# A change to a kernel

A Trainium2 kernel in Tile for eight cores. Each change is traced through the code before it is run; then its result is given, and at the end why.

## The inputs

From the reference program:

~~~python
kernel_name = 'mk_metaformer_d1_conv_nhwc128_9d13c5'
~~~

The reference program's inputs, by name, type and shape, before any split over the cores:

~~~text
x: bfloat16 [4, 256, 128, 128]
L0_conv_wq: bfloat16 [256, 256]
L0_conv_wk: bfloat16 [256, 256]
L0_conv_wv: bfloat16 [256, 256]
L0_conv_wo: bfloat16 [256, 256]
L0_conv_rq: bfloat16 [16, 16, 128, 128]
L0_conv_rk: bfloat16 [16, 16, 128, 128]
L0_conv_rv: bfloat16 [16, 16, 128, 128]
L0_conv_Gq: bfloat16 [16, 1, 1, 1]
L0_conv_Gk: bfloat16 [16, 1, 1, 1]
L0_conv_Gv1: bfloat16 [16, 1, 1, 1]
L0_conv_Gv2: bfloat16 [16, 1, 1, 1]
L0_ffn_gate_w: bfloat16 [64, 128]
L0_ffn_gate_b: bfloat16 [64]
L0_ffn_weight1: bfloat16 [64, 129, 512]
L0_ffn_weight2: bfloat16 [64, 513, 128]
~~~

## The kernel

This version passes the check below. Parts that the changes do not touch are left out, as marked.

~~~python
import concourse.bass as bass
from concourse import mybir
from concourse.masks import make_identity
dt = mybir.dt
AF = mybir.ActivationFunctionType
ALU = mybir.AluOpType
AX = mybir.AxisListType
GROUPS = [list(range(8))]
CORES = ("core_a", "core_b", "hbm")
def input_shard_spec():
    return {
        "x": (None, None, CORES, None),
        "L0_conv_rq": (None, CORES, None, None),
        "L0_conv_rk": (None, CORES, None, None),
        "L0_conv_rv": (None, CORES, None, None),
        "L0_conv_Gq": (CORES, None, None, None),
        "L0_conv_Gk": (CORES, None, None, None),
        "L0_ffn_weight1": (CORES, None, None),
        "L0_ffn_weight2": (CORES, None, None),
    }
def kernel(tc, ins, outs):
    nc = tc.nc
# ... lines 23 to 25 left out
    ACT, DVE, POOL, PE, SP = nc.scalar, nc.vector, nc.gpsimd, nc.tensor, nc.sync
    rcq = [[nc.dram_tensor(f"rcq{u}_{h}", [8, 2, 16, 1024], bf16) for h in range(2)] for u in range(8)]
    rcvv = [nc.dram_tensor(f"rcvv{u}", [8, 128, 384], bf16) for u in range(8)]
    abd = [nc.dram_tensor(f"abd{k}", [4, 8, 32, 512], bf16) for k in range(8)]
    crd = [nc.dram_tensor(f"crd{n}", [8, 128, 20], f32) for n in range(4)]
    ord_ = {J: nc.dram_tensor(f"ord{J}", [8, 8 * J, 128], f32) for J in (1, 3)}
    def coll(stream, out_ap, in_ap, rearrange=None, repeat=None, ns=15000, sizes=None):
        with tc.collective(replica_groups=GROUPS, shared_outs=[out_ap], sems=1, stream=stream) as cc:
            (recv,) = cc.sems
            inc = cc.remote_dma_broadcast_einops(out_ap, in_ap, remote_sem=recv, rearrange=rearrange, repeat=repeat, sizes=sizes)
            cc.wait_inc(recv, inc, acquire=[out_ap], expected_ns=ns)
    from contextlib import ExitStack
    top = ExitStack()
    cst = top.enter_context(tc.sbuf_pool(name="cst", bufs=1))
    ident = cst.tile([128, 128], bf16, name="ident")
    make_identity(nc, ident[:])
    ACT.preload_act_table_set("natural_log_exp_and_others")
    main = ExitStack()
    big = main.enter_context(tc.sbuf_pool(name="big", bufs=1))
    wk = main.enter_context(tc.sbuf_pool(name="wk", bufs=1))
    ps = main.enter_context(tc.psum_pool(name="ps", bufs=1))
    def WK(tag, bufs, shape, dtype):
        return wk.tile(shape, dtype, tag=tag, bufs=bufs, name=tag)
    HOT = ("nb", "mx", "rz", "rzb", "m28", "df8", "var8", "rs8", "st8")
    def SM(shape, dtype, name):
        return wk.tile(shape, dtype, tag="sm_" + name, bufs=2 if name in HOT else 1, name=name)
    def MISC(shape, dtype, name):
        return ps.tile(shape, dtype, tag="misc", bufs=2, name=name)
    def ACC(name):
        return ps.tile([128, 512], f32, tag="acc", bufs=2, name=name)
    def XT(u, eng=None):
        n, gb = u // 2, u % 2
        xt = WK("xt", 1, [128, 2, 8, 128], bf16)
        (eng or ACT).dma_start(xt[:], x[n, :, :, :].rearrange("(k p) g j -> p k g j", p=128)[:, :, 8 * gb:8 * gb + 8, :])
        return xt
    xts = {0: XT(0, SP)}
    wT = {}
    for nm in ("wq", "wk", "wv", "wo"):
        raw = WK("xr", 1, [128, 2, 256], bf16)
        SP.dma_start(raw[:], ins["L0_conv_" + nm][:, :].rearrange("(m p) c -> p m c", p=128))
        wt = cst.tile([128, 2, 256], bf16, name=nm + "T")
        for kh in range(2):
            pt = MISC([128, 2, 128], bf16, "pt")
            for m in range(2):
                PE.transpose(pt[:, m, :], raw[:, m, kh * 128:(kh + 1) * 128], ident[:])
            if nm in ("wq", "wk"):
                for m in range(2):
                    DVE.tensor_copy(wt[:, kh, :].rearrange("p (h m d c) -> p h m d c", h=2, m=2, d=4)[:, :, m, :, :],
                                    pt[:, m, :].rearrange("p (d h c) -> p h d c", d=4, h=2))
            else:
                DVE.tensor_copy(wt[:, kh, :], pt[:].rearrange("p a b -> p (a b)"))
        wT[nm] = wt
    gv1 = cst.tile([128, 16], f32, name="gv1")
    gv1b = cst.tile([128, 16], bf16, name="gv1b")
    SP.dma_start(gv1b[:], ins["L0_conv_Gv1"][:, :, :, :].rearrange("a b c d -> (a b c d)").partition_broadcast(128))
    DVE.tensor_copy(gv1[:], gv1b[:])
    vs = big.tile([128, 8, 8, 48], bf16, name="vs")
    POOL.memset(vs[:, :, :, 16:32], 0.0)
    def ln_a(st, rows, eps):
        m2 = SM([128, rows], f32, f"m2{rows}")
        df = SM([128, rows], f32, f"df{rows}")
        var = SM([128, rows], f32, f"var{rows}")
        rs = SM([128, rows], f32, f"rs{rows}")
        DVE.tensor_tensor(m2[:], st[:, :, 1], st[:, :, 4], ALU.add)
        DVE.tensor_tensor(df[:], st[:, :, 1], st[:, :, 4], ALU.subtract)
        DVE.tensor_tensor(var[:], st[:, :, 2], st[:, :, 5], ALU.add)
        DVE.tensor_tensor(df[:], df[:], df[:], ALU.mult)
        DVE.tensor_scalar(df[:], df[:], 0.25, eps, op0=ALU.mult, op1=ALU.add)
        DVE.scalar_tensor_tensor(var[:], var[:], 1.0 / 128, df[:], op0=ALU.mult, op1=ALU.add)
        ACT.activation(rs[:], var[:], AF.Ln)
        ACT.activation(rs[:], rs[:], AF.Exp, scale=-0.5)
        return m2, rs
    def ln_b(p, neg):
        m2, rs = p
        if neg:
            DVE.scalar_tensor_tensor(m2[:], m2[:], -0.5, rs[:], op0=ALU.mult, op1=ALU.mult)
        else:
            DVE.tensor_scalar(m2[:], m2[:], 0.5, None, op0=ALU.mult)
    def ln_params(st, rows, eps, neg):
        p = ln_a(st, rows, eps)
        ln_b(p, neg)
        return p
    PS = {}
    def pre_stats(u, part):
        v3 = xts[u][:].rearrange("p k g j -> p (k g) j")
        if part == 0:
            PS[u] = dict(st=SM([128, 16, 6], f32, "st16"))
        st = PS[u]["st"]
        for r in range(8 * part, 8 * part + 8):
            DVE.bn_stats(st[:, r, :], v3[:, r, :])
        if part == 1:
            PS[u]["mr"] = ln_params(st, 16, 1e-6, False)
    def pre_apply(u, part):
        v3 = xts[u][:].rearrange("p k g j -> p (k g) j")
        mean, rs = PS[u]["mr"]
        for r in range(8 * part, 8 * part + 8):
            DVE.tensor_scalar(v3[:, r, :], v3[:, r, :], mean[:, r:r + 1], rs[:, r:r + 1], op0=ALU.subtract, op1=ALU.mult)
    def pre_conv(u, idx):
        h, qk, ck = idx // 4, idx // 2 % 2, idx % 2
        xt = xts[u]
        if idx % 4 == 0:
            PS[u]["qs"] = WK("qs", 2, [128, 2, 4, 8, 32], bf16)
        qs = PS[u]["qs"]
# ... lines 129 to 136 left out
    def pre_v(u, g2):
        xt = xts[u]
        pv = MISC([128, 2, 256], f32, "pv")
        for gg in range(2):
            for kh in range(2):
                PE.matmul(pv[:, gg, :], xt[:, kh, 2 * g2 + gg, :], wT["wv"][:, kh, :], start=kh == 0, stop=kh == 1)
        for gg in range(2):
            o = vs[:, :, 2 * g2 + gg, :].rearrange("w d (h c) -> w d h c", c=16)[:, :, 0:3:2, :]
            i0 = pv[:, gg, :].rearrange("w (d h c) -> w d h c", d=8, h=2)
            i1 = gv1[:].rearrange("w (d h) -> w d h", h=2).unsqueeze(3).to_broadcast([128, 8, 2, 16])
            DVE.tensor_tensor(o, i0, i1, ALU.mult)
    def pre_send(u):
        coll("v", rcvv[u][:, :, :], vs[:].rearrange("w d g c -> w d (g c)"), rearrange="R P S F -> S R P F")
    def pre_ln(u):
        for part in range(2):
            pre_stats(u, part)
        for part in range(2):
            pre_apply(u, part)
    def pre_all(u):
        pre_ln(u)
        for i in range(8):
            pre_conv(u, i)
        for i in range(4):
            pre_v(u, i)
        pre_send(u)
    pre_all(0)
    xts[1] = XT(1, SP)
    gsc_b = cst.tile([128, 2], bf16, name="gsc_b")
    gsc = cst.tile([128, 2], f32, name="gsc")
# ... lines 166 to 170 left out
    for k in range(2):
        t1 = big.tile([128, 4, 4, 8, 32], bf16, tag=f"T1_{k}", bufs=1, name=f"T1_{k}")
        t2 = big.tile([128, 2, 2, 4, 8, 32], bf16, tag=f"T2_{k}", bufs=1, name=f"T2_{k}")
# ... lines 174 to 176 left out
    Rh = [big.tile([128, 2, 32, 128], bf16, tag=f"R{h}", bufs=1, name=f"R{h}") for h in range(2)]
# ... lines 178 to 192 left out
    gv2b = cst.tile([128, 1], bf16, name="gv2b")
    gv2 = cst.tile([128, 1], f32, name="gv2")
    ACT.dma_start(gv2b[:], ins["L0_conv_Gv2"][:, 0, 0, :].unsqueeze(1).to_broadcast([16, 8, 1]))
    DVE.tensor_copy(gv2[:], gv2b[:])
    rvT = big.tile([128, 128, 48], bf16, name="rvT")
# ... lines 198 to 215 left out
    gwT = cst.tile([128, 64], bf16, name="gwT")
    gwr = cst.tile([64, 128], bf16, name="gwr")
# ... lines 218 to 221 left out
    gbb = cst.tile([128, 1], bf16, name="gbb")
    gb_ = cst.tile([128, 1], f32, name="gb_")
# ... lines 224 to 226 left out
    pm16 = cst.tile([128, 1], f32, name="pm16")
    POOL.memset(pm16[0:64, :], 0.0)
    POOL.memset(pm16[64:128, :], 16.0)
    vts, K1s, Es, ABs, lgs = {}, {}, {}, {}, {}
    def load_v(u):
        vt = big.tile([128, 8, 8, 48], bf16, tag="vt", bufs=1, name="vt")
        SP.dma_start(vt[:].rearrange("w s g c -> w s (g c)"), rcvv[u][:, :, :].rearrange("s w f -> w s f"))
        vts[u] = vt
    def loads(k):
# ... lines 236 to 238 left out
        K1 = big.tile([128, 8, 128], bf16, tag="K1", bufs=2, name="K1")
# ... lines 240 to 256 left out
    def k1copy(k):
        K1, K1r = K1s[k]
        DVE.tensor_copy(K1[:].rearrange("p g (a b) -> p a g b", a=4), K1r[:])
    nbs = {}
    def scores(k, jgb):
        h = k % 2
        T1, T2 = Tb[k % 2]
        K1 = K1s[k][0]
        if jgb == 0:
            Es[k] = big.tile([128, 8, 2, 16, 32], bf16, tag="E", bufs=3, name="E")
            nbs[k] = SM([128, 1], f32, "nb")
        E, nb = Es[k], nbs[k]
        sc = ps.tile([128, 2, 512], f32, tag="sc", bufs=2, name="sc")
        for g in range(8):
            for rt in range(2):
                r0 = 64 * rt
                PE.matmul(
                    sc[:, rt, :].rearrange("w (a b i g) -> w a b i g", a=4, b=4, i=4)[:, :, :, :, g],
                    K1[r0:r0 + 64, g, :],
                    T1[r0:r0 + 64, :, :, g, 4 * jgb:4 * jgb + 4].rearrange("p i a b -> p a b i"),
                    start=g == 0, stop=False, skip_group_check=True,
                )
        for jp in range(2):
            for jg in range(4):
                for rt in range(2):
                    r0 = 64 * rt
                    PE.matmul(
                        sc[:, rt, :].rearrange("w (a b i) -> w a b i", a=4, b=4)[:, 2 * jp:2 * jp + 2, jg, :],
                        Rh[h][r0:r0 + 64, jp, 4 * jgb + jg, :],
                        T2[r0:r0 + 64, jp, :, :, :, 4 * jgb + jg].rearrange("p a i g -> p a (i g)"),
                        start=False, stop=jp == 1 and jg == 3, skip_group_check=True,
                    )
        if jgb == 0:
            mx = SM([128, 1], f32, "mx")
            DVE.tensor_reduce(mx[:], sc[:].rearrange("w a b -> w (a b)"), axis=AX.X, op=ALU.max)
            DVE.tensor_scalar(nb[:], mx[:], -1.0 / 16, 12.0, op0=ALU.mult, op1=ALU.add)
        ACT.activation(E[:, jgb, :, :, :].rearrange("w a b c -> w (a b c)"), sc[:].rearrange("w a b -> w (a b)"),
                       AF.Exp, bias=nb[:], scale=1.0 / 16)
    rzs = {}
    def zsum(k):
        E = Es[k]
        rz = SM([128, 2, 32], f32, "rz")
        rzb = SM([128, 2, 32], bf16, "rzb")
        for rt in range(2):
            pz = ACC("pz")
            for jgb in range(8):
                PE.matmul(pz[:], ident[:], E[:, jgb, rt, :, :].rearrange("w a b -> w (a b)"), start=jgb == 0, stop=jgb == 7)
            DVE.tensor_reduce(rz[:, rt, :], pz[:].rearrange("w (a i) -> w i a", a=16), axis=AX.X, op=ALU.add)
        DVE.reciprocal(rz[:], rz[:])
        DVE.tensor_copy(rzb[:], rz[:])
        rzs[k] = rzb
    def norm(k, rt):
        E = Es[k]
        DVE.tensor_tensor(E[:, :, rt, :, :], E[:, :, rt, :, :],
                          rzs[k][:, rt, :].unsqueeze(1).unsqueeze(1).to_broadcast([128, 8, 16, 32]), ALU.mult)
    def ab_tile(u, q):
        vt = vts[u]
        E2 = (Es[2 * u], Es[2 * u + 1])
        if q == 0:
            ABs[u] = WK("ab", 1, [128, 8, 512], bf16)
        AB = ABs[u]
        if q < 4:
            ic = q
            pa = ACC("pa")
            for h in range(2):
                for il in range(2):
                    i = 2 * ic + il
                    ev = E2[h][:, :, i // 4, :, :].rearrange("w jb (a b) ig -> w a jb b ig", a=4)
                    for g2 in range(2):
                        for t in range(4):
                            g8 = 4 * g2 + t
                            PE.matmul(
                                pa[32 * t:32 * t + 32, il * 256 + g2 * 128: il * 256 + (g2 + 1) * 128].rearrange("p (a b c) -> p a b c", a=4, b=8),
                                vt[:, i, g8, 16 * h:16 * h + 32],
                                ev[:, :, :, :, (i % 4) * 8 + g8],
                                start=h == 0 and il == 0 and g2 == 0, stop=h == 1, skip_group_check=True,
                                tile_position=(0, 32 * t),
                            )
            ABC(AB[:, 2 * ic:2 * ic + 2, 0:256], pa[:].rearrange("p (a b) -> p a b", a=2))
        else:
            jc = q - 4
            pb = ACC("pb")
            for h in range(2):
                for jl in range(8):
                    jg = 8 * jc + jl
                    for jq in range(4):
                        PE.matmul(
                            pb[32 * jq:32 * jq + 32, jl * 64:(jl + 1) * 64].rearrange("p (r i) -> p r i", r=2),
                            rvT[:, 32 * jq + jg, 16 * h:16 * h + 32],
                            E2[h][:, jg // 4, :, 4 * jq + jg % 4, :],
                            start=h == 0 and jl == 0, stop=h == 1, skip_group_check=True,
                            tile_position=(0, 32 * jq),
                        )
            ABC(AB[:, :, 256:512].rearrange("p i (j g) -> p i j g", g=8)[:, :, 8 * jc:8 * jc + 8, :],
                pb[:].rearrange("p (j i g) -> p i j g", j=8, i=8))
        if q == 7:
            coll("ab", abd[u][:, :, :, :], AB[:], rearrange="R (t c) S F -> S t R c F", ns=12000, sizes={"t": 4})
    abc_n = [0]
    def ABC(o, i):
        abc_n[0] += 1
        if abc_n[0] % 2:
            ACT.activation(o, i, AF.Copy)
        else:
            DVE.tensor_copy(o, i)
    trs = {}
    def tx(u, m, gh):
        tr = WK("tr", 2, [128, 8, 4, 128], bf16)
        coll("t", tr[:], P[u][m][:, 4 * gh:4 * gh + 4, :], repeat="R p g j -> S p R g j")
        trs[u, m, gh] = tr
    def put(u, m, gh):
        n, gb = u // 2, u % 2
        ov = out[n, m * 128:(m + 1) * 128, :, :].rearrange("p (r q) j -> p r q j", r=8)[:, :, 8 * gb + 4 * gh:8 * gb + 4 * gh + 4, :]
        SP.dma_start(ov, trs[u, m, gh][:])
    P = {}
    def ldx(u, m, eng=ACT):
        n, gb = u // 2, u % 2
        xr = WK("xr", 1, [128, 8, 128], bf16)
        eng.dma_start(xr[:], x[n, m * 128:(m + 1) * 128, 8 * gb:8 * gb + 8, :])
        P[u][("xr", m)] = xr
    def post_load(u, eng=ACT):
        n, gb = u // 2, u % 2
        if gb == 0:
            lgs[n] = big.tile([128, 2048], f32, tag="lg", bufs=1, name="lg")
        P[u] = {}
        ldx(u, 0, eng)
        ABr = WK("ab", 1, [128, 2, 4, 512], bf16)
        for k in range(2):
            eng.dma_start(ABr[:, k, :, :], abd[u][:, 4 * k:4 * k + 4, :, :].rearrange("t s c f -> (s c) t f"))
        P[u]["ab"] = ABr
    def wo(u, m, gh):
        p = P[u]
        if gh == 0:
            p[m] = WK("tb", 2, [128, 8, 128], bf16)
        xr, ABr, tb = p[("xr", m)], p["ab"], p[m]
        pw = MISC([128, 4, 128], f32, "pw")
        PE.matmul(pw[:].rearrange("p a b -> p (a b)"), ident[:], xr[:, 4 * gh:4 * gh + 4, :].rearrange("p a b -> p (a b)"),
                  start=True, stop=False)
        for k in range(2):
            PE.matmul(pw[:], wT["wo"][:, k, m * 128:(m + 1) * 128], ABr[:, k, :, gh * 128:(gh + 1) * 128], start=False, stop=False)
        for k in range(2):
            PE.matmul(
                pw[:].rearrange("p g (q j) -> p g q j", q=4), wT["wo"][:, k, m * 128:(m + 1) * 128],
                ABr[:, k, :, 256:512].rearrange("p q (j g) -> p g q j", g=8)[:, 4 * gh:4 * gh + 4, :, :],
                start=False, stop=k == 1)
        ACT.activation(tb[:, 4 * gh:4 * gh + 4, :], pw[:], AF.Copy)
        if (m, gh) == (0, 1):
            ldx(u, 1)
    def pstats(u, m):
        st = SM([128, 8, 6], f32, "st8")
        for r in range(8):
            DVE.bn_stats(st[:, r, :], P[u][m][:, r, :])
        P[u][("mr", m)] = ln_a(st, 8, 1e-5)
    def papply(u, m):
        ln_b(P[u][("mr", m)], True)
        nm, rs = P[u][("mr", m)]
        ln = WK("ln", 2, [128, 8, 128], bf16)
        for r in range(8):
            ACT.activation(ln[:, r, :], P[u][m][:, r, :], AF.Identity, scale=rs[:, r:r + 1], bias=nm[:, r:r + 1])
        P[u][("ln", m)] = ln
    def gate(u, m, gq):
        ln = P[u][("ln", m)]
        lT = WK("lT", 2, [128, 512], bf16)
        pt = MISC([128, 4, 128], bf16, "pt")
        for a in range(4):
            PE.transpose(pt[:, a, :], ln[:, 4 * gq + a, :], ident[:])
        DVE.tensor_copy(lT[:], pt[:].rearrange("p a b -> p (a b)"))
        P[u][("lT", m, gq)] = lT
    def gate2(u, m, gq):
        lg = lgs[u // 2]
        lT = P[u][("lT", m, gq)]
        pl = MISC([128, 512], f32, "pl")
        PE.matmul(pl[64 * m:64 * m + 64, :], gwT[:], lT[:], start=True, stop=True, tile_position=(0, 64 * m))
        c0 = (u % 2) * 1024 + gq * 512
        ACT.activation(lg[64 * m:64 * m + 64, c0:c0 + 512], pl[64 * m:64 * m + 64, :], AF.Identity, bias=gb_[64 * m:64 * m + 64, :])
    def cand(n):
        lg = lgs[n]
        meta = SM([128, 20], f32, "meta")
        ix = SM([128, 8], dt.uint32, "ix")
        DVE.max(meta[:, 0:8], lg[:])
        DVE.max_index(ix[:], meta[:, 0:8], lg[:])
        ng = SM([128, 1], f32, "ng")
        DVE.tensor_scalar(ng[:], meta[:, 0:1], -1.0, None, op0=ALU.mult)
        se = SM([128, 2], f32, "se")
        for z in range(2):
            junk = WK("xr", 1, [128, 1024], bf16)
            ACT.activation(junk[:], lg[:, 1024 * z:1024 * z + 1024], AF.Exp, bias=ng[:], accum_out=se[:, z:z + 1])
        DVE.tensor_tensor(meta[:, 16:17], se[:, 0:1], se[:, 1:2], ALU.add)
        lo = SM([128, 8], dt.uint32, "lo")
        hi = SM([128, 8], dt.uint32, "hi")
        DVE.tensor_scalar(lo[:], ix[:], 127, None, op0=ALU.bitwise_and)
        DVE.tensor_scalar(hi[:], ix[:], 7, None, op0=ALU.logical_shift_right)
        lof = SM([128, 8], f32, "lof")
        hif = SM([128, 8], f32, "hif")
        DVE.tensor_copy(lof[:], lo[:])
        DVE.tensor_copy(hif[:], hi[:])
        tmp = SM([128, 8], f32, "tmp")
        DVE.tensor_scalar(tmp[:], pm16[:].to_broadcast([128, 8]), 1024.0, None, op0=ALU.mult)
        DVE.tensor_tensor(tmp[:], tmp[:], hif[:], ALU.add)
        DVE.scalar_tensor_tensor(meta[:, 8:16], lof[:], 128.0, tmp[:], op0=ALU.mult, op1=ALU.add)
        DVE.memset(meta[:, 17:20], 0.0)
        coll("cand", crd[n][:, :, :], meta[:], repeat="R p f -> S R p f", ns=8000)
    io = cst.tile([128, 128], f32, name="io")
    POOL.iota(io[:], [[1, 128]], base=0, channel_multiplier=0, allow_small_or_imprecise_dtypes=True)
    toks = cst.tile([128, 4, 4], f32, name="toks")
    prob = cst.tile([128, 4, 4], f32, name="prob")
    W, F = {}, {}
    def cand_load(n):
        lm = W[n]["lm"]
        for hf in range(2):
            SP.dma_start(lm[64 * hf:64 * hf + 64, :, :], crd[n][:, :, :].rearrange("r (m e) f -> e (r m) f", m=2))
    def merge_a(n):
        lm, Lc, Tk = W[n]["lm"], W[n]["Lc"], W[n]["Tk"]
        DVE.tensor_copy(Lc[:].rearrange("p (a k) -> p a k", k=8), lm[:, :, 0:8])
        v8, pos, posf, ngm = CA(8, f32), CA(8, dt.uint32), CA(8, f32), CA(1, f32)
        DVE.max(v8, Lc[:])
        DVE.max_index(pos, v8, Lc[:])
        DVE.tensor_copy(posf, pos)
        DVE.tensor_scalar(ngm, v8[:, 0:1], -1.0, None, op0=ALU.mult)
        ew, p8 = CA(16, f32), CA(8, f32)
        ACT.activation(ew, lm[:, :, 0], AF.Exp, bias=ngm)
        ACT.activation(p8, v8, AF.Exp, bias=ngm)
        for r in range(8):
            DVE.tensor_scalar(Tk[:, 16 * r:16 * r + 16].rearrange("p (a k) -> p a k", k=8), lm[:, 2 * r:2 * r + 2, 8:16],
                              16.0 * r, None, op0=ALU.add)
        F[n] = dict(posf=posf, ew=ew, p8=p8)
    def merge_b(n):
        lm, Lc, Tk = W[n]["lm"], W[n]["Lc"], W[n]["Tk"]
        posf, ew, p8 = (F[n][x_] for x_ in ("posf", "ew", "p8"))
        t8, tot = CA(8, f32), CA(1, f32)
        for k in range(8):
            DVE.scalar_tensor_tensor(Lc[:], io[:], posf[:, k:k + 1], Tk[:], op0=ALU.is_equal, op1=ALU.mult, accum_out=t8[:, k:k + 1])
        DVE.scalar_tensor_tensor(ew, ew, 1.0, lm[:, :, 16], op0=ALU.mult, op1=ALU.mult, accum_out=tot)
        DVE.reciprocal(tot, tot)
        for hf in range(2):
            q = slice(64 * hf, 64 * hf + 64)
            DVE.tensor_copy(toks[q, n, :], t8[q, hf::2])
            DVE.tensor_scalar(prob[q, n, :], p8[q, hf::2], tot[q, :], None, op0=ALU.mult)
        gii = CA(4, dt.uint32)
        DVE.tensor_scalar(gii, toks[:, n, :], 32768.0 * n, None, op0=ALU.add)
        F[n]["gii"] = gii
    def ffn_weights():
        i1, i2 = ins["L0_ffn_weight1"], ins["L0_ffn_weight2"]
        w1 = big.tile([128, 8, 512], bf16, tag="T1_0", bufs=1, name="w1")
        w2 = big.tile([128, 8, 4, 128], bf16, tag="T2_0", bufs=1, name="w2")
        w1b = big.tile([1, 8, 640], bf16, tag="R0", bufs=1, name="w1b")
        SP.dma_start(w1[:], i1[:, 0:128, :].rearrange("e d h -> d e h"))
        for e in range(8):
            SP.dma_start(w2[:, e, :, :], i2[e, 0:512, :].rearrange("(c p) o -> p c o", p=128))
        SP.dma_start(w1b[:, :, 0:512], i1[:, 128:129, :].rearrange("e d h -> d e h"))
        SP.dma_start(w1b[:, :, 512:640], i2[:, 512:513, :].rearrange("e d o -> d e o"))
        W.update(w1=w1, w2=w2, w1b=w1b)
    ones = cst.tile([1, 4], bf16, name="ones")
    DVE.memset(ones[:], 1.0)
    onec = cst.tile([128, 1], bf16, name="onec")
    DVE.memset(onec[:], 1.0)
    pmask = cst.tile([128, 8], bf16, name="pmask")
    pid = nc.vector.partition_id()
    pm2 = cst.tile([128, 64], bf16, name="pm2")
    DVE.tensor_tensor(pm2[:], ident[:, 0:64], ident[:, 64:128], ALU.add)
    DVE.tensor_copy(pmask[:], pm2[:, bass.ds(pid * 8, 8)])
    def fbuf(n):
        if n < 2:
            return big.tile([128, 4096], bf16, tag="T1_1" if n == 0 else "T2_1", bufs=1, name=f"fb{n}")
        return big.tile([128, 8192], bf16, tag="E", bufs=3, name=f"fb{n}")
    def CA(cols, dtype, parts=128):
        e = cols if dtype == bf16 else 2 * cols
        o = W["ca"]
        W["ca"] = o + (e + 1) // 2 * 2
        v = W["c"][0:parts, o:o + e]
        return v if dtype == bf16 else v.bitcast(dtype)
    def consts():
        c = big.tile([128, 8192], bf16, tag="R1", bufs=1, name="fc")
        W.update(c=c, ca=384)
        for n in range(4):
            W[n] = dict(lm=CA(320, f32).rearrange("p (a b) -> p a b", b=20), Lc=CA(128, f32), Tk=CA(128, f32),
                        osb=CA(128, f32))
        idf = c[:, 0:256].bitcast(f32)
        make_identity(nc, idf)
        tri = c[:, 256:384]
        POOL.memset(tri, 1.0)
        POOL.affine_select(tri, tri, pattern=[[1, 128]], compare_op=ALU.is_gt, fill=0.0, base=0, channel_multiplier=-1)
        W.update(idf=idf, tri=tri)
    rows = out[:, :, :, :].rearrange("n o i j -> (n o i) j")
    def SCP(name):
        return ps.tile([128, 2, 512], f32, tag="sc", bufs=2, name=name)
    def fb_alloc(n):
        fb = fbuf(n)
        F[n].update(fb=fb, Tr=fb[:, 0:512].rearrange("p (c d) -> p c d", c=4))
    def gat(n):
        for c in range(4):
            POOL.indirect_dma_start(out=F[n]["Tr"][:, c, :], out_offset=None, in_=rows,
                                    in_offset=bass.IndirectOffsetOnAxis(ap=F[n]["gii"][:, c:c + 1], axis=0))
    def eqs(n):
        fb = F[n]["fb"]
        tp = SCP("trow")
        trow = tp[:, 0, :]
        for c in range(4):
            PE.transpose(trow[:, 128 * c:128 * c + 128], toks[:, n, c:c + 1].to_broadcast([128, 128]), W["idf"])
        eq = fb[:, 512:2560].rearrange("p (c d) -> p c d", c=4)
        for c in range(4):
            DVE.tensor_scalar(eq[:, c, :], trow[:], toks[:, n, c:c + 1], None, op0=ALU.is_equal)
        eqd = fb[:, 2560:3072].rearrange("p (c d) -> p c d", c=4)
        for c in range(4):
            DVE.tensor_tensor(eqd[:, c, :], eq[:, c, 128 * c:128 * c + 128], W["tri"], ALU.mult)
        pcnt = tp[:, 1, :]
        for d in range(4):
            for c in range(d + 1):
                PE.matmul(pcnt[:, d:d + 1], eq[:, c, 128 * d:128 * d + 128] if c < d else eqd[:, d, :], onec[:],
                          start=d == 0 and c == 0, stop=c == d, skip_group_check=True)
        si, sii = CA(4, f32), CA(4, dt.uint32)
        DVE.scalar_tensor_tensor(si, pcnt[:, 0:4], 262144.0, toks[:, n, :], op0=ALU.mult, op1=ALU.add)
        DVE.tensor_scalar(sii, si, 32768.0 * n, None, op0=ALU.add)
        F[n].update(eq=eq, sii=sii)
    def pool_rows(ns):
        J = len(ns)
        st = CA(24 * J, f32).rearrange("p (a b) -> p a b", b=6)
        for j, n in enumerate(ns):
            for c in range(4):
                DVE.bn_stats(st[:, 4 * j + c, :], F[n]["Tr"][:, c, :])
        mean, rs = ln_params(st, 4 * J, 1e-5, False)
        pp = SCP("pp")[:, 0, :]
        for j, n in enumerate(ns):
            lr = F[n]["fb"][:, 3072:3584].rearrange("p (c d) -> p c d", c=4)
            Pc = CA(32, bf16).rearrange("p (c e) -> p c e", c=4)
            for c in range(4):
                z = 4 * j + c
                DVE.tensor_scalar(lr[:, c, :], F[n]["Tr"][:, c, :], mean[:, z:z + 1], rs[:, z:z + 1], op0=ALU.subtract, op1=ALU.mult)
                DVE.tensor_scalar(Pc[:, c, :], pmask[:], prob[:, n, c:c + 1], None, op0=ALU.mult)
            for c in range(4):
                PE.matmul(pp[:, 8 * j:8 * j + 8], lr[:, c, :], Pc[:, c, :], start=j == 0 and c == 0, stop=c == 3, skip_group_check=True)
        plT = CA(8 * J, bf16).rearrange("p (e j) -> p e j", e=8)
        DVE.tensor_copy(plT, pp[:, 0:8 * J].rearrange("p (j e) -> p e j", e=8))
        F["pl", J] = plT
    def experts(ns):
        J = len(ns)
        plT = F["pl", J]
        w1, w2, w1b = W["w1"], W["w2"], W["w1b"]
        ph = SCP("ph")[:, 0, :]
        for z in range(32):
            e, c = z // 4, z % 4
            PE.matmul(ph[:, J * z:J * z + J], w1[:, e, 128 * c:128 * c + 128], plT[:, e, :], start=z == 0, stop=False, skip_group_check=True)
        for z in range(32):
            e, c = z // 4, z % 4
            PE.matmul(ph[:, J * z:J * z + J], w1b[:, e, 128 * c:128 * c + 128], ones[:, 0:J], start=False, stop=True, skip_group_check=True)
        hT = CA(32 * J, bf16)
        ACT.activation(hT, ph[:, 0:32 * J], AF.Gelu)
        po = SCP("po")
        for z in range(32):
            e, c = z // 4, z % 4
            PE.matmul(po[:, 0, J * e:J * e + J], w2[:, e, c, :], hT[:, J * z:J * z + J], start=z == 0, stop=False, skip_group_check=True)
        for e in range(8):
            PE.matmul(po[:, 0, J * e:J * e + J], w1b[:, e, 512:640], ones[:, 0:J], start=False, stop=True, skip_group_check=True)
        oT = CA(8 * J, f32)
        DVE.tensor_copy(oT.rearrange("p (j e) -> p e j", e=8), po[:, 0, 0:8 * J].rearrange("p (e j) -> p e j", e=8))
        PE.transpose(po[0:8 * J, 1, 0:128], oT, W["idf"])
        o8 = CA(128, f32, 8 * J)
        DVE.tensor_copy(o8, po[0:8 * J, 1, 0:128])
        F["o8", J] = o8
    def send_o(J):
        o8 = F["o8", J]
        coll("o", ord_[J][:, :, :], o8, repeat="R p f -> S R p f", ns=8000)
    def new_rows(n, j, J):
        fb, Tr, eq = (F[n][x_] for x_ in ("fb", "Tr", "eq"))
        osb = W[n]["osb"]
        for hf in range(2):
            SP.dma_start(osb[64 * hf:64 * hf + 64, :], ord_[J][:, 8 * j:8 * j + 8, :])
        Ws = fb[:, 2560:3072].rearrange("p (c d) -> p c d", c=4)
        for c in range(4):
            DVE.tensor_scalar(Ws[:, c, :], osb[:], prob[:, n, c:c + 1], None, op0=ALU.mult)
        pr = SCP("pr")[:, 0, :]
        for d in range(4):
            for c in range(4):
                PE.matmul(pr[:, 128 * d:128 * d + 128], eq[:, c, 128 * d:128 * d + 128], Ws[:, c, :], start=c == 0, stop=c == 3)
        orow = fb[:, 3584:4096].rearrange("p (c d) -> p c d", c=4)
        DVE.tensor_tensor(orow, pr[:].rearrange("p (c d) -> p c d", c=4), Tr, ALU.add)
        F[n]["orow"] = orow
    def scat(n):
        for d in range(4):
            POOL.indirect_dma_start(
                out=rows, out_offset=bass.IndirectOffsetOnAxis(ap=F[n]["sii"][:, d:d + 1], axis=0),
                in_=F[n]["orow"][:, d, :], in_offset=None, bounds_check=131071, oob_is_err=False)
    E_ = mybir.EngineType
    with tc.manual_schedule(engines={E_.PE, E_.Activation, E_.DVE, E_.SP, E_.Pool}):
# ... lines 640 to 644 left out
        def slot(u, s):
            k = 2 * u + s // 8
            w2, w3 = u + 2, u + 3
            if s in (0, 8) and k > 0:
                zsum(k - 1)
            if u == 0:
                if s in (4, 8):
                    rv_setup(s // 8)
            if s == 0 and u > 1:
                wo(u - 2, 0, 1)
            if s in (1, 2) and k > 0:
                norm(k - 1, s - 1)
            if s in (2, 3) and u > 1:
                wo(u - 2, 1, s - 2)
            if s in (1, 2, 3) and w2 < 8:
                for i in ((0, 1), (2, 3, 4), (5, 6, 7))[s - 1]:
                    pre_conv(w2, i)
            if 4 <= s <= 7 and u > 0:
                ab_tile(u - 1, 2 * s - 8)
                ab_tile(u - 1, 2 * s - 7)
            if u > 1:
                v_ = u - 2
                if s in (1, 4, 9, 12):
                    i = (1, 4, 9, 12).index(s)
                    tx(v_, i // 2, i % 2)
                if s in (4, 9, 12):
                    i = (4, 9, 12).index(s)
                    put(v_, i // 2, i % 2)
                if s == 3:
                    pstats(v_, 0)
                if s == 4:
                    pstats(v_, 1)
                if s == 5:
                    papply(v_, 0)
                if s == 7:
                    papply(v_, 1)
                if 9 <= s <= 12:
                    gate(v_, (s - 9) // 2, (s - 9) % 2)
                if 11 <= s <= 14:
                    gate2(v_, (s - 11) // 2, (s - 11) % 2)
                if s == 15:
                    put(v_, 1, 1)
                if s == 15 and u % 2 == 1:
                    cand((u - 3) // 2)
            if w2 < 8 and s in (9, 10):
                pre_v(w2, 2 * s - 18)
                pre_v(w2, 2 * s - 17)
                if s == 10:
                    pre_send(w2)
            if w3 < 8:
                if s == 11:
# ... lines 696 to 701 left out
            if s in (11, 12):
                norm(k - 1, s - 11)
            if s == 12 and u > 0:
                post_load(u - 1)
            if s == 15 and u > 0:
                wo(u - 1, 0, 0)
            if s == 7 and u > 0:
                load_v(u)
        for u in range(8):
            for s in range(16):
                k = 2 * u + s // 8
                if u == 7 and s == 8:
                    ffn_weights()
                scores(k, s % 8)
                slot(u, s)
                if s % 8 == 7 and k + 2 < 16:
                    loads(k + 2)
                    k1copy(k + 2)
        zsum(15)
        norm(15, 0)
        norm(15, 1)
        consts()
        cand_load(0)
        cand_load(1)
        wo(6, 0, 1)
        tx(6, 0, 0)
        wo(6, 1, 0)
        tx(6, 0, 1)
        put(6, 0, 0)
        wo(6, 1, 1)
        put(6, 0, 1)
        pstats(6, 0)
        merge_a(0)
        tx(6, 1, 0)
        cand_load(2)
        put(6, 1, 0)
        for q in range(8):
            ab_tile(7, q)
            if q == 0:
                papply(6, 0)
            if q == 1:
                merge_b(0)
            if q == 2:
                pstats(6, 1)
            if q == 3:
                merge_a(1)
            if q == 4:
                papply(6, 1)
            if q == 5:
                merge_b(1)
            if q == 6:
                merge_a(2)
        post_load(7, SP)
        tx(6, 1, 1)
        put(6, 1, 1)
        for gq in range(2):
            gate(6, 0, gq)
        merge_b(2)
        for gq in range(2):
            gate2(6, 0, gq)
        for gq in range(2):
            gate(6, 1, gq)
        for gq in range(2):
            gate2(6, 1, gq)
        for n in range(3):
            fb_alloc(n)
        for n in range(3):
            gat(n)
        eqs(0)
        wo(7, 0, 0)
        wo(7, 0, 1)
        tx(7, 0, 0)
        put(7, 0, 0)
        pstats(7, 0)
        wo(7, 1, 0)
        tx(7, 0, 1)
        put(7, 0, 1)
        papply(7, 0)
        wo(7, 1, 1)
        tx(7, 1, 0)
        put(7, 1, 0)
        pstats(7, 1)
        for gq in range(2):
            gate(7, 0, gq)
        papply(7, 1)
        for gq in range(2):
            gate2(7, 0, gq)
        for gq in range(2):
            gate(7, 1, gq)
        eqs(1)
        tx(7, 1, 1)
        for gq in range(2):
            gate2(7, 1, gq)
        cand(3)
        pool_rows((0, 1, 2))
        eqs(2)
        cand_load(3)
        put(7, 1, 1)
        experts((0, 1, 2))
        send_o(3)
        merge_a(3)
        merge_b(3)
        fb_alloc(3)
        gat(3)
        eqs(3)
        for n in range(3):
            new_rows(n, n, 3)
        scat(0)
        scat(1)
        pool_rows((3,))
        experts((3,))
        send_o(1)
        scat(2)
        new_rows(3, 0, 1)
        scat(3)
    main.close()
    top.close()
~~~

## The check

Each version is built for the chip and then run in the instruction-level simulator with its race detector on. The run must end, and the outputs must be finite and agree with the reference within bounds. A version can fail by a data race, a semaphore race, a deadlock, NaN or inf, wrong values, a read of memory that it has not written, or a refusal by the build. The simulator fills memory that was never written with NaN and refuses most reads of bytes that still belong to an earlier tile. Tile gives a tile its slot at its first write; tiles of one tag take their slots in the order in which the code first writes them, while other ready work may be reordered; a deadlock over slots is found when the kernel is built.

## Change 1, to the kernel above

~~~diff
--- before.py
+++ after.py
@@ -28,7 +28,7 @@
     rcvv = [nc.dram_tensor(f"rcvv{u}", [8, 128, 384], bf16) for u in range(8)]
     abd = [nc.dram_tensor(f"abd{k}", [4, 8, 32, 512], bf16) for k in range(8)]
     crd = [nc.dram_tensor(f"crd{n}", [8, 128, 20], f32) for n in range(4)]
-    ord_ = {J: nc.dram_tensor(f"ord{J}", [8, 8 * J, 128], f32) for J in (1, 3)}
+    ord_ = {ns: nc.dram_tensor(f"ord{ns[0]}", [8, 8 * len(ns), 128], f32) for ns in ((0, 1), (2,), (3,))}
     def coll(stream, out_ap, in_ap, rearrange=None, repeat=None, ns=15000, sizes=None):
         with tc.collective(replica_groups=GROUPS, shared_outs=[out_ap], sems=1, stream=stream) as cc:
             (recv,) = cc.sems
@@ -428,19 +428,15 @@
         PE.matmul(pl[64 * m:64 * m + 64, :], gwT[:], lT[:], start=True, stop=True, tile_position=(0, 64 * m))
         c0 = (u % 2) * 1024 + gq * 512
         ACT.activation(lg[64 * m:64 * m + 64, c0:c0 + 512], pl[64 * m:64 * m + 64, :], AF.Identity, bias=gb_[64 * m:64 * m + 64, :])
-    def cand(n):
+    C = {}
+    def cand_a(n):
         lg = lgs[n]
         meta = SM([128, 20], f32, "meta")
         ix = SM([128, 8], dt.uint32, "ix")
         DVE.max(meta[:, 0:8], lg[:])
-        DVE.max_index(ix[:], meta[:, 0:8], lg[:])
         ng = SM([128, 1], f32, "ng")
         DVE.tensor_scalar(ng[:], meta[:, 0:1], -1.0, None, op0=ALU.mult)
-        se = SM([128, 2], f32, "se")
-        for z in range(2):
-            junk = WK("xr", 1, [128, 1024], bf16)
-            ACT.activation(junk[:], lg[:, 1024 * z:1024 * z + 1024], AF.Exp, bias=ng[:], accum_out=se[:, z:z + 1])
-        DVE.tensor_tensor(meta[:, 16:17], se[:, 0:1], se[:, 1:2], ALU.add)
+        DVE.max_index(ix[:], meta[:, 0:8], lg[:])
         lo = SM([128, 8], dt.uint32, "lo")
         hi = SM([128, 8], dt.uint32, "hi")
         DVE.tensor_scalar(lo[:], ix[:], 127, None, op0=ALU.bitwise_and)
@@ -454,6 +450,17 @@
         DVE.tensor_tensor(tmp[:], tmp[:], hif[:], ALU.add)
         DVE.scalar_tensor_tensor(meta[:, 8:16], lof[:], 128.0, tmp[:], op0=ALU.mult, op1=ALU.add)
         DVE.memset(meta[:, 17:20], 0.0)
+        C[n] = dict(meta=meta, ng=ng)
+    def cand_b(n):
+        lg = lgs[n]
+        se = SM([128, 2], f32, "se")
+        for z in range(2):
+            junk = WK("qs", 2, [128, 1024], bf16)
+            ACT.activation(junk[:], lg[:, 1024 * z:1024 * z + 1024], AF.Exp, bias=C[n]["ng"][:], accum_out=se[:, z:z + 1])
+        C[n]["se"] = se
+    def cand_c(n):
+        meta, se = C[n]["meta"], C[n]["se"]
+        DVE.tensor_tensor(meta[:, 16:17], se[:, 0:1], se[:, 1:2], ALU.add)
         coll("cand", crd[n][:, :, :], meta[:], repeat="R p f -> S R p f", ns=8000)
     io = cst.tile([128, 128], f32, name="io")
     POOL.iota(io[:], [[1, 128]], base=0, channel_multiplier=0, allow_small_or_imprecise_dtypes=True)
@@ -498,15 +505,13 @@
         i1, i2 = ins["L0_ffn_weight1"], ins["L0_ffn_weight2"]
         w1 = big.tile([128, 8, 512], bf16, tag="T1_0", bufs=1, name="w1")
         w2 = big.tile([128, 8, 4, 128], bf16, tag="T2_0", bufs=1, name="w2")
-        w1b = big.tile([1, 8, 640], bf16, tag="R0", bufs=1, name="w1b")
+        wb = CA(640, bf16, 8)
         SP.dma_start(w1[:], i1[:, 0:128, :].rearrange("e d h -> d e h"))
         for e in range(8):
             SP.dma_start(w2[:, e, :, :], i2[e, 0:512, :].rearrange("(c p) o -> p c o", p=128))
-        SP.dma_start(w1b[:, :, 0:512], i1[:, 128:129, :].rearrange("e d h -> d e h"))
-        SP.dma_start(w1b[:, :, 512:640], i2[:, 512:513, :].rearrange("e d o -> d e o"))
-        W.update(w1=w1, w2=w2, w1b=w1b)
-    ones = cst.tile([1, 4], bf16, name="ones")
-    DVE.memset(ones[:], 1.0)
+        SP.dma_start(wb[:, 0:512], i1[:, 128, :])
+        SP.dma_start(wb[:, 512:640], i2[:, 512, :])
+        W.update(w1=w1, w2=w2, wb=wb)
     onec = cst.tile([128, 1], bf16, name="onec")
     DVE.memset(onec[:], 1.0)
     pmask = cst.tile([128, 8], bf16, name="pmask")
@@ -514,10 +519,6 @@
     pm2 = cst.tile([128, 64], bf16, name="pm2")
     DVE.tensor_tensor(pm2[:], ident[:, 0:64], ident[:, 64:128], ALU.add)
     DVE.tensor_copy(pmask[:], pm2[:, bass.ds(pid * 8, 8)])
-    def fbuf(n):
-        if n < 2:
-            return big.tile([128, 4096], bf16, tag="T1_1" if n == 0 else "T2_1", bufs=1, name=f"fb{n}")
-        return big.tile([128, 8192], bf16, tag="E", bufs=3, name=f"fb{n}")
     def CA(cols, dtype, parts=128):
         e = cols if dtype == bf16 else 2 * cols
         o = W["ca"]
@@ -525,7 +526,7 @@
         v = W["c"][0:parts, o:o + e]
         return v if dtype == bf16 else v.bitcast(dtype)
     def consts():
-        c = big.tile([128, 8192], bf16, tag="R1", bufs=1, name="fc")
+        c = big.tile([128, 8192], bf16, tag="R0", bufs=1, name="fc")
         W.update(c=c, ca=384)
         for n in range(4):
             W[n] = dict(lm=CA(320, f32).rearrange("p (a b) -> p a b", b=20), Lc=CA(128, f32), Tk=CA(128, f32),
@@ -539,17 +540,23 @@
     rows = out[:, :, :, :].rearrange("n o i j -> (n o i) j")
     def SCP(name):
         return ps.tile([128, 2, 512], f32, tag="sc", bufs=2, name=name)
+    def PB(early, name):
+        return ACC(name) if early else SCP(name)[:, 0, :]
     def fb_alloc(n):
-        fb = fbuf(n)
+        if n == 0:
+            W["fbE"] = big.tile([128, 8192], bf16, tag="E", bufs=3, name="fbE")
+        if n < 2:
+            fb = W["fbE"][:, 4096 * n:4096 * n + 4096]
+        else:
+            fb = big.tile([128, 4096], bf16, tag="T1_1" if n == 2 else "T2_1", bufs=1, name=f"fb{n}")
         F[n].update(fb=fb, Tr=fb[:, 0:512].rearrange("p (c d) -> p c d", c=4))
     def gat(n):
         for c in range(4):
             POOL.indirect_dma_start(out=F[n]["Tr"][:, c, :], out_offset=None, in_=rows,
                                     in_offset=bass.IndirectOffsetOnAxis(ap=F[n]["gii"][:, c:c + 1], axis=0))
-    def eqs(n):
+    def eqs_a(n):
         fb = F[n]["fb"]
-        tp = SCP("trow")
-        trow = tp[:, 0, :]
+        trow = PB(n < 2, "trow")
         for c in range(4):
             PE.transpose(trow[:, 128 * c:128 * c + 128], toks[:, n, c:c + 1].to_broadcast([128, 128]), W["idf"])
         eq = fb[:, 512:2560].rearrange("p (c d) -> p c d", c=4)
@@ -558,7 +565,10 @@
         eqd = fb[:, 2560:3072].rearrange("p (c d) -> p c d", c=4)
         for c in range(4):
             DVE.tensor_tensor(eqd[:, c, :], eq[:, c, 128 * c:128 * c + 128], W["tri"], ALU.mult)
-        pcnt = tp[:, 1, :]
+        F[n].update(eq=eq, eqd=eqd)
+    def eqs_b(n):
+        eq, eqd = F[n]["eq"], F[n]["eqd"]
+        pcnt = PB(n < 2, "pcnt")
         for d in range(4):
             for c in range(d + 1):
                 PE.matmul(pcnt[:, d:d + 1], eq[:, c, 128 * d:128 * d + 128] if c < d else eqd[:, d, :], onec[:],
@@ -566,60 +576,77 @@
         si, sii = CA(4, f32), CA(4, dt.uint32)
         DVE.scalar_tensor_tensor(si, pcnt[:, 0:4], 262144.0, toks[:, n, :], op0=ALU.mult, op1=ALU.add)
         DVE.tensor_scalar(sii, si, 32768.0 * n, None, op0=ALU.add)
-        F[n].update(eq=eq, sii=sii)
-    def pool_rows(ns):
+        F[n].update(sii=sii)
+    def rows_a(ns):
         J = len(ns)
         st = CA(24 * J, f32).rearrange("p (a b) -> p a b", b=6)
         for j, n in enumerate(ns):
             for c in range(4):
                 DVE.bn_stats(st[:, 4 * j + c, :], F[n]["Tr"][:, c, :])
-        mean, rs = ln_params(st, 4 * J, 1e-5, False)
-        pp = SCP("pp")[:, 0, :]
+        F["ln", ns] = ln_a(st, 4 * J, 1e-5)
+        for n in ns:
+            Pc = CA(32, bf16).rearrange("p (c e) -> p c e", c=4)
+            for c in range(4):
+                DVE.tensor_scalar(Pc[:, c, :], pmask[:], prob[:, n, c:c + 1], None, op0=ALU.mult)
+            F[n]["Pc"] = Pc
+    def rows_b(ns):
+        ln_b(F["ln", ns], False)
+        mean, rs = F["ln", ns]
         for j, n in enumerate(ns):
             lr = F[n]["fb"][:, 3072:3584].rearrange("p (c d) -> p c d", c=4)
-            Pc = CA(32, bf16).rearrange("p (c e) -> p c e", c=4)
             for c in range(4):
                 z = 4 * j + c
                 DVE.tensor_scalar(lr[:, c, :], F[n]["Tr"][:, c, :], mean[:, z:z + 1], rs[:, z:z + 1], op0=ALU.subtract, op1=ALU.mult)
-                DVE.tensor_scalar(Pc[:, c, :], pmask[:], prob[:, n, c:c + 1], None, op0=ALU.mult)
+            F[n]["lr"] = lr
+    def rows_c(ns):
+        J = len(ns)
+        pp = SCP("pp")[:, 0, :]
+        for j, n in enumerate(ns):
             for c in range(4):
-                PE.matmul(pp[:, 8 * j:8 * j + 8], lr[:, c, :], Pc[:, c, :], start=j == 0 and c == 0, stop=c == 3, skip_group_check=True)
+                PE.matmul(pp[:, 8 * j:8 * j + 8], F[n]["lr"][:, c, :], F[n]["Pc"][:, c, :], start=j == 0 and c == 0, stop=c == 3, skip_group_check=True)
         plT = CA(8 * J, bf16).rearrange("p (e j) -> p e j", e=8)
         DVE.tensor_copy(plT, pp[:, 0:8 * J].rearrange("p (j e) -> p e j", e=8))
-        F["pl", J] = plT
-    def experts(ns):
+        F["pl", ns] = plT
+    def exp_a(ns):
         J = len(ns)
-        plT = F["pl", J]
-        w1, w2, w1b = W["w1"], W["w2"], W["w1b"]
+        plT, w1, wb = F["pl", ns], W["w1"], W["wb"]
         ph = SCP("ph")[:, 0, :]
+        for j in range(J):
+            for c in range(4):
+                PE.matmul(ph[:, 0:32 * J].rearrange("p (e c j) -> p e c j", e=8, c=4)[:, :, c, j], wb[:, 128 * c:128 * c + 128], ident[0:8, 0:8],
+                          start=j == 0 and c == 0, stop=False, skip_group_check=True)
         for z in range(32):
             e, c = z // 4, z % 4
-            PE.matmul(ph[:, J * z:J * z + J], w1[:, e, 128 * c:128 * c + 128], plT[:, e, :], start=z == 0, stop=False, skip_group_check=True)
+            PE.matmul(ph[:, J * z:J * z + J], w1[:, e, 128 * c:128 * c + 128], plT[:, e, :], start=False, stop=True, skip_group_check=True)
+        hT = CA(32 * J, bf16)
+        ACT.activation(hT, ph[:, 0:32 * J], AF.Gelu)
+        F["h", ns] = hT
+    def exp_b(ns):
+        J = len(ns)
+        hT, w2, wb = F["h", ns], W["w2"], W["wb"]
+        po = SCP("po")
+        for j in range(J):
+            PE.matmul(po[:, 0, 0:8 * J].rearrange("p (j e) -> p j e", j=J)[:, j, :], wb[:, 512:640], ident[0:8, 0:8],
+                      start=j == 0, stop=False, skip_group_check=True)
         for z in range(32):
             e, c = z // 4, z % 4
-            PE.matmul(ph[:, J * z:J * z + J], w1b[:, e, 128 * c:128 * c + 128], ones[:, 0:J], start=False, stop=True, skip_group_check=True)
-        hT = CA(32 * J, bf16)
-        ACT.activation(hT, ph[:, 0:32 * J], AF.Gelu)
-        po = SCP("po")
-        for z in range(32):
-            e, c = z // 4, z % 4
-            PE.matmul(po[:, 0, J * e:J * e + J], w2[:, e, c, :], hT[:, J * z:J * z + J], start=z == 0, stop=False, skip_group_check=True)
-        for e in range(8):
-            PE.matmul(po[:, 0, J * e:J * e + J], w1b[:, e, 512:640], ones[:, 0:J], start=False, stop=True, skip_group_check=True)
+            PE.matmul(po[:, 0, 0:8 * J].rearrange("p (j e) -> p j e", j=J)[:, :, e], w2[:, e, c, :], hT[:, J * z:J * z + J],
+                      start=False, stop=c == 3, skip_group_check=True)
         oT = CA(8 * J, f32)
-        DVE.tensor_copy(oT.rearrange("p (j e) -> p e j", e=8), po[:, 0, 0:8 * J].rearrange("p (e j) -> p e j", e=8))
+        DVE.tensor_copy(oT, po[:, 0, 0:8 * J])
+        F["o", ns] = (po, oT)
+    def exp_c(ns):
+        J = len(ns)
+        po, oT = F["o", ns]
         PE.transpose(po[0:8 * J, 1, 0:128], oT, W["idf"])
-        o8 = CA(128, f32, 8 * J)
+        o8 = F[ns[0]]["fb"][0:8 * J, 3584:3840].bitcast(f32)
         DVE.tensor_copy(o8, po[0:8 * J, 1, 0:128])
-        F["o8", J] = o8
-    def send_o(J):
-        o8 = F["o8", J]
-        coll("o", ord_[J][:, :, :], o8, repeat="R p f -> S R p f", ns=8000)
-    def new_rows(n, j, J):
+        coll("o", ord_[ns][:, :, :], o8, repeat="R p f -> S R p f", ns=8000)
+    def new_rows(n, j, ns):
         fb, Tr, eq = (F[n][x_] for x_ in ("fb", "Tr", "eq"))
         osb = W[n]["osb"]
         for hf in range(2):
-            SP.dma_start(osb[64 * hf:64 * hf + 64, :], ord_[J][:, 8 * j:8 * j + 8, :])
+            SP.dma_start(osb[64 * hf:64 * hf + 64, :], ord_[ns][:, 8 * j:8 * j + 8, :])
         Ws = fb[:, 2560:3072].rearrange("p (c d) -> p c d", c=4)
         for c in range(4):
             DVE.tensor_scalar(Ws[:, c, :], osb[:], prob[:, n, c:c + 1], None, op0=ALU.mult)
@@ -685,7 +712,11 @@
                 if s == 15:
                     put(v_, 1, 1)
                 if s == 15 and u % 2 == 1:
-                    cand((u - 3) // 2)
+                    cand_a((u - 3) // 2)
+                if u in (4, 6) and s == 0:
+                    cand_b((u - 4) // 2)
+                if u in (4, 6) and s == 2:
+                    cand_c((u - 4) // 2)
             if w2 < 8 and s in (9, 10):
                 pre_v(w2, 2 * s - 18)
                 pre_v(w2, 2 * s - 17)
@@ -707,10 +738,33 @@
                 wo(u - 1, 0, 0)
             if s == 7 and u > 0:
                 load_v(u)
+            if u == 7:
+                if s == 9:
+                    merge_a(0)
+                if s == 10:
+                    merge_b(0)
+                if s == 11:
+                    merge_a(1)
+                if s == 12:
+                    merge_b(1)
+                    for n in range(2):
+                        fb_alloc(n)
+                        gat(n)
+                if s == 13:
+                    eqs_a(0)
+                if s == 14:
+                    eqs_a(1)
+                    eqs_b(0)
+                if s == 15:
+                    eqs_b(1)
+                    rows_a((0, 1))
         for u in range(8):
             for s in range(16):
                 k = 2 * u + s // 8
                 if u == 7 and s == 8:
+                    consts()
+                    cand_load(0)
+                    cand_load(1)
                     ffn_weights()
                 scores(k, s % 8)
                 slot(u, s)
@@ -720,54 +774,53 @@
         zsum(15)
         norm(15, 0)
         norm(15, 1)
-        consts()
-        cand_load(0)
-        cand_load(1)
         wo(6, 0, 1)
+        cand_b(2)
+        cand_c(2)
         tx(6, 0, 0)
         wo(6, 1, 0)
         tx(6, 0, 1)
+        wo(6, 1, 1)
+        rows_b((0, 1))
+        cand_load(2)
         put(6, 0, 0)
-        wo(6, 1, 1)
         put(6, 0, 1)
-        pstats(6, 0)
-        merge_a(0)
-        tx(6, 1, 0)
-        cand_load(2)
-        put(6, 1, 0)
         for q in range(8):
             ab_tile(7, q)
             if q == 0:
+                pstats(6, 0)
+                rows_c((0, 1))
+            if q == 1:
                 papply(6, 0)
-            if q == 1:
-                merge_b(0)
             if q == 2:
+                exp_a((0, 1))
                 pstats(6, 1)
             if q == 3:
-                merge_a(1)
+                papply(6, 1)
             if q == 4:
-                papply(6, 1)
+                exp_b((0, 1))
             if q == 5:
-                merge_b(1)
-            if q == 6:
-                merge_a(2)
+                exp_c((0, 1))
         post_load(7, SP)
-        tx(6, 1, 1)
-        put(6, 1, 1)
+        merge_a(2)
         for gq in range(2):
             gate(6, 0, gq)
         merge_b(2)
+        fb_alloc(2)
+        gat(2)
         for gq in range(2):
             gate2(6, 0, gq)
+        tx(6, 1, 0)
+        put(6, 1, 0)
+        tx(6, 1, 1)
+        put(6, 1, 1)
         for gq in range(2):
             gate(6, 1, gq)
         for gq in range(2):
             gate2(6, 1, gq)
-        for n in range(3):
-            fb_alloc(n)
-        for n in range(3):
-            gat(n)
-        eqs(0)
+        new_rows(0, 0, (0, 1))
+        scat(0)
+        eqs_a(2)
         wo(7, 0, 0)
         wo(7, 0, 1)
         tx(7, 0, 0)
@@ -778,6 +831,7 @@
         put(7, 0, 1)
         papply(7, 0)
         wo(7, 1, 1)
+        eqs_b(2)
         tx(7, 1, 0)
         put(7, 1, 0)
         pstats(7, 1)
@@ -786,33 +840,39 @@
         papply(7, 1)
         for gq in range(2):
             gate2(7, 0, gq)
+        tx(7, 1, 1)
         for gq in range(2):
             gate(7, 1, gq)
-        eqs(1)
-        tx(7, 1, 1)
         for gq in range(2):
             gate2(7, 1, gq)
-        cand(3)
-        pool_rows((0, 1, 2))
-        eqs(2)
+        cand_a(3)
+        cand_b(3)
+        rows_a((2,))
+        cand_c(3)
+        rows_b((2,))
         cand_load(3)
         put(7, 1, 1)
-        experts((0, 1, 2))
-        send_o(3)
+        new_rows(1, 1, (0, 1))
+        rows_c((2,))
+        exp_a((2,))
+        exp_b((2,))
         merge_a(3)
         merge_b(3)
         fb_alloc(3)
         gat(3)
-        eqs(3)
-        for n in range(3):
-            new_rows(n, n, 3)
-        scat(0)
+        exp_c((2,))
+        eqs_a(3)
         scat(1)
-        pool_rows((3,))
-        experts((3,))
-        send_o(1)
+        eqs_b(3)
+        rows_a((3,))
+        rows_b((3,))
+        rows_c((3,))
+        exp_a((3,))
+        new_rows(2, 0, (2,))
+        exp_b((3,))
+        exp_c((3,))
         scat(2)
-        new_rows(3, 0, 1)
+        new_rows(3, 0, (3,))
         scat(3)
     main.close()
     top.close()
~~~

### Trace

**1. Hunks in order.**
- `ord_`: keyed by tuples, `[8, 8*len(ns), 128]`.
- `cand` splits into `cand_a/b/c`; `junk` moves from tag `xr` to `qs`.
- `ffn_weights`: `w1b` in R0 becomes `wb = CA(640, bf16, 8)`; `ones` and `fbuf` go.
- `consts`: tag R1 becomes R0.
- `fb_alloc`: fb0 and fb1 are halves of one E tile; fb2 is T1_1, fb3 is T2_1.
- `eqs`, `pool_rows`, `experts` split; early `trow`/`pcnt` use tag `acc`; bias matmuls come first; `o8` moves to fb columns 3584:3840.
- `slot`, main loop and tail: images 0 and 1 move into u=7; the tail is reordered.

**2. `cand` pieces.** `cand_a` runs at s=15 of u=3, 5, 7 (n=0, 1, 2), `cand_b` at s=0 and `cand_c` at s=2 of u=4, 6, then in the tail. Could `lg` (bufs=1) be overwritten before `cand_b` reads it? `lgs[1]` is named at u=3 s=12, but its first write is `gate2(2,0,0)` at u=4 s=11, after the reads at u=4 s=0. `lgs[2]` is first written at u=6 s=11, after `cand_b(1)`; `lgs[3]` by `gate2(6,0,0)` in the tail, after `cand_b(2)`. `meta` gets 0:8, 8:16 and 17:20 in `cand_a` and column 16 in `cand_c`, before the send. Single-buffer `meta`, `ng` and `se` are next written only at a later image's turn.

**3. `junk` in `qs`.** It is 1024 of 2048 bf16 elements, so it fits. At u=4 s=0 the preceding `qs` tiles come from `pre_conv(5,0)` and `pre_conv(5,4)`, called at u=3 s=1..3. Their readers lie in the left-out part of `pre_conv`, which is called at no later step for that unit. New `qs` tiles begin at u=4 s=1, behind the two junks.

**4. R0 for `consts`.** Who reads `Rh[0]` last? `scores` uses `Rh[h]` with h = k%2, so k=14, u=7 s=0..7. `consts()` stands at s=8, before `scores(15,0)`, which needs `Rh[1]`. `cand_load`, `ffn_weights` and then `merge_a(0)` at s=9 follow, so `W["c"]`, `W["ca"]` and `W[n]` exist.

**5. Room in `c` (8192 elements).** Start 384; four images × (640+256+256+256) = 5632, giving 6016; `wb` 640 gives 6656. `merge_a` takes 16+16+16+2+32+16 = 98 and `merge_b` 16+2+8 = 26, four times 496, giving 7152. `eqs_b` 16×4 gives 7216. `st` for J=2,1,1 is 192, giving 7408; `Pc` 128, `plT` 32, `hT` 128, `oT` 64 give 7760. It fits.

**6. fb slots.** `fbE` is the 17th E tile on three slots, so it follows E13. E13's last readers are `ab_tile(6, 0..7)` at u=7 s=4..7; `gat(0)` writes at s=12. E14 and E15 keep the other slots for `ab_tile(7, q)`. T1_1 and T2_1 (4096 elements each) are last read by `scores(15,7)`; `gat(2)` and `gat(3)` come in the tail.

**7. Rows gathered early.** Images 0 and 1 are units 0..3; the last put, `put(3,1,1)`, is at u=5 s=15, and `gat` at u=7 s=12 follows it. Image 2 is units 4 and 5, ended by `put(5,1,1)` at u=7 s=15, before `gat(2)`. `scat(0)` and `scat(1)` add 32768·n, so they touch their own image; duplicates go beyond 131071 and are dropped.

**8. PSUM.** `trow` and `pcnt` of n<2 each take an `acc` tile and are consumed inside `eqs_a` or `eqs_b`; no `acc` tile stays live over another allocation of two. `po` is held from `exp_b` to `exp_c`; for (0,1) only `ab_tile` and `acc` lie between, for (2,) only merges and `gat(3)`. So `sc` rotation cannot wait on a later reader.

**9. Bias first.** Is `ph` summed properly? For J=2, bias matmul (c,j) writes columns 2(4e+c)+j, equal to J·z+j. Only (0,0) has `start`. The Trainium skill's PSUM page says such a matmul clears the bits of the whole bank over the quadrants written, a strided output sets bits only on addressed columns, and a clear bit means overwrite. Each later bias therefore overwrites its columns, and the 32 `w1` products add. Contraction is `wb[0:8]` with `ident[0:8, 0:8]`, both bf16 from partition 0, yielding `wb[e, p]`. `po` uses columns 8j+e: J bias matmuls cover all 8J columns, then four products per e add. `oT` copies that order directly, and the transpose yields rows 8j+e, as `ord_[ns][:, 8*j:8*j+8, :]` reads.

**10. `o8` under `orow`.** 256 bf16 columns bitcast to 128 f32, partitions 0..8J-1. `new_rows(0)` writes `orow` over 3584:4096 after reading `osb`, which comes from the received broadcast. Could the local send still be reading? `o8` is a slice of a tracked tile, and Tile records the read by the broadcast; the write also comes behind that collective's wait and load. `lr` (3072:3584) and `Ws` (2560:3072, over `eqd`) are separate; `eqs_b(n)` precedes `new_rows(n)` for every n.

**11. LN names.** J=2 gives rows=8, hence `m28` and `rs8`, shared with `pstats`, bufs=2. Is there a clash? `rows_a((0,1))` at u=7 s=15 follows `papply(5,1)` at s=7; `rows_b` precedes `pstats(6,0)`. At `pstats(6,1)` (q=2) the slot held by `rows_a` is free. J=1 uses single-buffer rows=4 names: `rows_b((2,))` ends before `rows_a((3,))`.

**12. Tail rings.** `tr` has two: `tx(6,0,0)` and `tx(6,0,1)` reuse tiles put at s=12 and s=15; both are put before `tx(6,1,0)`. `tb(6,1)` is sent by `tx(6,1,1)` and read by `papply(6,1)` before `wo(7,1,0)`. `ABr(6)` is read last by `wo(6,1,1)`, before `ab_tile(7,0)`. `ln` tiles are read by all `gate(6,..)` calls before `papply(7,0)`. `xr(6,1)` is done before `post_load(7)`. No acquisition waits for a release that comes later in program order.

**13. Names.** `C`, `F[n]["Pc"]`, `["lr"]`, `F["h", ns]`, `F["o", ns]` and `W["wb"]` are all set before use; no call to `fbuf`, `ones`, `send_o` or `experts` remains. `wb` columns 0:512 and 512:640 are both loaded from `[8, 512]` and `[8, 128]` slices.

**14. Forecast.** No fault was found. The riskiest new access is `orow` written over `o8` while it is broadcast; the receipt-dependent `osb` load and Tile's dependency on the same tile close it. Next comes `fbE` in E13's slot, closed by `ab_tile(u - 1, 2 * s - 7)` ending at s=7. The version is expected to pass; the remaining doubt lies in the left-out part of `pre_conv` and in the reordered collectives.

Verdict before the run: it passes the check (chance of passing: 80 in 100).

### Result

The version passed the check.

## Why change 1 passed

A near version deadlocked:

~~~text
concourse.bass_interp.DeadlockException: Deadlock detected!
Tile xr_5355 (needed by I-5356, InstActivation from kernel.py::459) is waiting for a slot of tag 'xr' (without tag= or offset=, a tile's tag is its name) of pool 'wk' (bufs=1); all of that tag's slots are held by xr_5352.
Tile pw_5444 (needed by I-5445, InstMatmult from kernel.py::392) is waiting for a slot of tag 'misc' of pool 'ps' (bufs=2); all of that tag's slots are held by pq_5395, pq_5399.
Tile vt_6140 (needed by I-6141, InstDMACopy from kernel.py::233) is waiting for a slot of tag 'vt' (without tag= or offset=, a tile's tag is its name) of pool 'big' (bufs=1); all of that tag's slots are held by vt_4771.
[cut]
~~~

From that version to this one:

~~~diff
--- before.py
+++ after.py
@@ -456,5 +456,5 @@
         se = SM([128, 2], f32, "se")
         for z in range(2):
-            junk = WK("xr" if n == 0 else "xt", 1, [128, 1024], bf16)
+            junk = WK("qs", 2, [128, 1024], bf16)
             ACT.activation(junk[:], lg[:, 1024 * z:1024 * z + 1024], AF.Exp, bias=C[n]["ng"][:], accum_out=se[:, z:z + 1])
         C[n]["se"] = se
~~~

The easiest place to break was the scratch tile of `cand_b`, which for images 0 and 1 now runs at `s == 0`, of u=4 for image 0. In that same call of `slot` `wo(2, 0, 1)` stands earlier and ends with `ldx(u, 1)`, so the single `xr` slot then holds data that only `wo(2, 1, 0)` and `wo(2, 1, 1)` read, at s=2 and 3.

The near version took `xr` for n=0. Its message shows `xr_5355`, needed by the activation I-5356, waiting for `xr_5352`, likely that `ldx` tile. PE runs ahead, but the matmul I-5445 cannot get `pw_5444`: both `misc` slots are held by `pq_5395` and `pq_5399`, likely from `pre_conv` at s=1. Their evacuation is left out; likely it stands behind the stopped ACT work. `vt_6140` likely only follows from this.

`junk = WK("qs", 2, [128, 1024], bf16)` prevents it: the two previous `qs` tiles come from `pre_conv(5, 0)` and `pre_conv(5, 4)` at u=3, and new ones start only at u=4, s=1.

The old kernel also used `xr`, in `cand` at s=15. There the last reader, `wo(2, 0, 1)`, was in reach: ACT had issued every score exponential up to then, and two `misc` slots sufficed for both `pw` tiles.

The deciding rule, that a tile waits while all of its tag's slots are held, comes from the message.

On a chip. No chip run of this version is shown, and a pass in the simulator leaves that open.

The trace in hindsight. The forecast was right. Step 3 decided it: it places both `junk` tiles between the `qs` tiles of u=3 and of u=4. It rests on left-out readers inside `pre_conv`, and it never asks what `xr` would have done.

Two are weak. Step 12's "No acquisition waits for a release that comes later" holds for the tail it treats, but in `slot` at s=11 `gate` wants an `lT` slot that `gate2` frees afterwards. Step 10's "behind that collective's wait and load" shows data arriving from the senders, not that this core's pushes have finished reading `o8`; the tracked dependency on the tile carries that step.

The pass settles, for the simulator, the doubts about `pre_conv` and the reordered collectives.

To carry over. When a scratch write moves to another step, look up which tile holds its tag's slot there and whether that tile's last reader can still issue while the writing engine stands still, counting the PSUM slots the other engine needs to get there.
